# A change to a kernel

A Trainium2 kernel in raw Bass. Each change is traced through the code before it is run; then its result is given, and at the end why.

## The inputs

From the reference program:

~~~python
kernel_name = 'mk_adaln_attn_ffn_d1_seqx_r8_04c0f9'
~~~

The reference program's inputs, by name, type and shape:

~~~text
x: float32 [8, 128, 128]
itok_B_0_63: int32 [8]
condB_zX: float32 [8]
condB_zY: float32 [8]
condB_zR: float32 [8]
L0_cond_W: float32 [64, 128, 128]
L0_cond_b: float32 [64, 128]
L0_attn_Wq: float32 [128, 128]
L0_attn_bq: float32 [128]
L0_attn_Wk: float32 [128, 128]
L0_attn_bk: float32 [128]
L0_attn_Wv: float32 [128, 128]
L0_attn_bv: float32 [128]
L0_attn_Wo: float32 [128, 128]
L0_attn_bo: float32 [128]
L0_attn_Wq_lsr: float32 [16, 8, 32]
L0_attn_Wk_lsr: float32 [16, 8, 32]
L0_ffn_Wg: float32 [128, 8]
L0_ffn_W1: float32 [8, 128, 256]
L0_ffn_W2: float32 [8, 128, 256]
L0_ffn_W3: float32 [8, 256, 128]
~~~

## The kernel

This version passes the check below. Parts that the changes do not touch are left out, as marked.

~~~python
import concourse.bass as bass
from concourse import mybir
from contextlib import ExitStack
def adaln_attention_reaction_moe(
    nc: bass.Bass,
    x: bass.AP,
    category: bass.AP,
    coef_x: bass.AP,
    coef_y: bass.AP,
    coef_r: bass.AP,
    cond_w: bass.AP,
    cond_b: bass.AP,
    wq: bass.AP,
    bq: bass.AP,
    wk: bass.AP,
    bk: bass.AP,
    wv: bass.AP,
    bv: bass.AP,
    wo: bass.AP,
    bo: bass.AP,
    wq_lsr: bass.AP,
    wk_lsr: bass.AP,
# ... lines 23 to 27 left out
):
# ... lines 29 to 33 left out
    ALU = mybir.AluOpType
    ACT = mybir.ActivationFunctionType
    AX = mybir.AxisListType.X
    B, T, D = x.shape
    CATS = cond_w.shape[0]
    H, DH, RANK = wq_lsr.shape
    E, _, HID = w1.shape
    PAIRS = B // 2
    HALF = B // 2
    QR = 4
    QC = H // QR
    STEPS = 2 * B
    TOPK = 2
    SCALE = float(RANK) ** -0.5
    MASKED = -1e30
    REGION = B * T + 2 * T
    FIRST = 8
    MORE = 9
    TILES = FIRST + E + MORE
    ROWS = E * REGION + (MORE + 1) * T
    PARTS = 16
    PART = ROWS // PARTS
    BLANK_P = 120
    LINES = TOPK * B * T
    NOWHERE = 1 << 20
    PAY = D + 2
    GROUP = 4
    SIZES = [1, 1, 2, 4, 2, 4, 2, 3, 3, 3]
    GROUPS = len(SIZES)
    UNIT = [(0, 2), (2, 2), (4, 2), (6, 1), (7, 1)]
# ... lines 64 to 66 left out
    with ctx:
        def sb(name, shape, dt=F32):
            return ctx.enter_context(nc.sbuf_tensor(name, shape, dt))
        def pb(name, n=512):
            return ctx.enter_context(nc.psum_tensor(name, [128, n], F32))
        def sem(name):
            return ctx.enter_context(nc.semaphore(name))
# ... lines 74 to 124 left out
        w12_lo = sb("w12_lo", [D, E, 2 * HID], F32R)
        coef = sb("coef", [T, 2, B])
        xT = sb("xT", [D, B, T])
        hT = sb("hT", [D, B, T])
# ... lines 129 to 142 left out
        yT = sb("yT", [128, 2, T])
        x1 = sb("x1", [T, B, D + 2])
        side_sum = sb("side_sum", [T, 2, D])
        react = sb("react", [T, 2, D])
# ... lines 147 to 197 left out
        sorted_du = nc.dram_tensor("sorted_du", [ROWS, PAY], F32).ap()
        blank_rows = nc.dram_tensor("blank_rows", [PART, PAY], F32).ap()
        y_lines = nc.dram_tensor("y_lines", [LINES, D], F32).ap()
# ... lines 201 to 240 left out
        wk_mm = sem("wk_mm")
        wk_cp = sem("wk_cp")
        cols_cp = sem("cols_cp")
        cast_done = sem("cast_done")
        onehot_done = sem("onehot_done")
        cb_mm = sem("cb_mm")
        cb_cp = sem("cb_cp")
        coef_done = sem("coef_done")
        hi_done = sem("hi_done")
        lo_done = sem("lo_done")
        xbo_done = sem("xbo_done")
        xT_mm = sem("xT_mm")
        xT_cp = [sem("xT_cp0"), sem("xT_cp1")]
        hT_mm = sem("hT_mm")
        hT_cp = sem("hT_cp")
        q_mm = sem("q_mm")
        q_cp = sem("q_cp")
        k_mm = sem("k_mm")
        k_low = sem("k_low")
        k_high = sem("k_high")
        v_mm = sem("v_mm")
        v_cp = sem("v_cp")
        bv_mm = sem("bv_mm")
        bias_done = sem("bias_done")
        s_done = sem("s_done")
        max_done = sem("max_done")
        exp_done = sem("exp_done")
        pT_done = sem("pT_done")
        pT_cp = [sem("pT_cp0"), sem("pT_cp1")]
        av_done = sem("av_done")
        inv_done = sem("inv_done")
        inv_spread = sem("inv_spread")
        invT_mm = sem("invT_mm")
        pair_cp = sem("pair_cp")
        yT_cp = sem("yT_cp")
        o_done = sem("o_done")
        x1_done = sem("x1_done")
        x1_edges = sem("x1_edges")
        lap_done = sem("lap_done")
        side_done = sem("side_done")
        react_done = sem("react_done")
        rx_done = sem("rx_done")
        dup_done = sem("dup_done")
        du_done = sem("du_done")
        duT_mm = sem("duT_mm")
        lg_mm = sem("lg_mm")
        lg_cp = sem("lg_cp")
        top_done = sem("top_done")
        index_done = sem("index_done")
        index_f = sem("index_f")
        chosen_done = sem("chosen_done")
        gap_done = sem("gap_done")
        gap_tanh = sem("gap_tanh")
        pay_du = sem("pay_du")
        pay_gate = sem("pay_gate")
        pos_mm = sem("pos_mm")
        place_mul = sem("place_mul")
        place_sum = sem("place_sum")
        placed = sem("placed")
        count_cp = sem("count_cp")
        base_done = sem("base_done")
        table_step = sem("table_step")
        experts_known = sem("experts_known")
        rows_known = sem("rows_known")
        du_out = [sem("du_out0"), sem("du_out1")]
        x_in = [sem(f"x_in{g}") for g in range(GROUPS)]
        x_tr = sem("x_tr")
        x_hi = sem("x_hi")
        x_lo = sem("x_lo")
        uv_done = sem("uv_done")
        tanh_done = sem("tanh_done")
        silu_done = sem("silu_done")
        hid_done = sem("hid_done")
        turned = sem("turned")
        turn_cp = sem("turn_cp")
        y_done = sem("y_done")
        y_cp = sem("y_cp")
# ... lines 318 to 322 left out
        def s_bank(n, i):
            return ps_s[n % 2][:, 512 * i:512 * i + 512]
        def uv_bank(t):
            return ps_s[(t + 1) % 2][:, 0:512]
        x_bank = ps_s[0][:, 512:1024]
        def turned_x_bank(g):
            return ps_t[:, 256:384] if g == 1 else x_bank
        def turn_bank(t):
            return (ps_s[1][:, 512:768], ps_t[:, 0:256])[t % 2]
        y_bank = ps_t[:, 512:640]
        def tail_bank(u):
            return (ps_u, ps_u, ps_u, ps_s[0], ps_m)[u]
        def choice_bank(p):
            return ps_m if p == PAIRS - 1 else ps_u
        def inv_bank(u):
            return ps_s[1][:, 768:896] if u == 4 else ps_t[:, 512:512 + T * UNIT[u][1]]
        def inverse_step(u):
            return (5, 9, 13, 15)[u]
        def invT_copied(u):
            return (1, 3, 5, 6, 8)[u]
        def duT_copied(p):
            return (2, 4, 7, 9)[p]
        def units_of(p):
            return (1, 2, 3, 5)[p]
        def second_half_by_act(n):
            return n % 2 == 0 and n >= 6
        def first_tile(g):
            return sum(SIZES[:g])
        def group_of(t):
            return max(g for g in range(GROUPS) if first_tile(g) <= t)
        SECOND = group_of(FIRST)
        def turn_after(g):
            return first_tile(g) - 2
        def batches(u):
            return slice(UNIT[u][0], UNIT[u][0] + UNIT[u][1])
        def slots_of(u):
            return slice(UNIT[u][0] % 2, UNIT[u][0] % 2 + UNIT[u][1])
        def terms(u):
            if u < 3:
                return [part[:, slots_of(u), :] for part in (side_sum, react, react_x, du_part)]
            return [hT[:, 2 * i:2 * i + 2, :][:, slots_of(u), :] for i in range(4)]
        def y_tile(t):
            return xT[:, B - 1, :] if t == TILES - 1 else ring[:, t, :]
        def load_line(queue, p):
            queue.wait_ge(y_out[0], 16 * (FIRST + E))
            if p >= PAIRS // 2:
                queue.wait_ge(y_out[1], 16 * MORE)
                queue.wait_ge(res_done, p - 1)
            queue.dma_start(line[:, 2 * (p % 2):2 * (p % 2) + 2, :, :].rearrange("t b k d -> t b (k d)"),
                            y_lines[2 * TOPK * T * p:2 * TOPK * T * (p + 1), :]
                            .rearrange("(b t k) d -> t b (k d)", b=2, k=TOPK)).then_inc(line_in[p], 16)
        def store(queue, p):
            queue.wait_ge(res_done, p + 1)
            queue.dma_start(out[2 * p:2 * p + 2].rearrange("b t d -> t b d"), result[:, 2 * p:2 * p + 2, :])\
                 .then_inc(out_done, 16)
        def x_tile(t):
            return x_tiles[:, t, :]
        block = ctx.enter_context(nc.Block())
        @block.sync
        def _(sp):
            def gather_weights(batches):
                for b in batches:
                    cat = sp.value_load(cat_row[0:1, b:b + 1], min_val=0, max_val=CATS - 1)
                    sp.dma_start(cond_w_sb[:, b, :], cond_w[bass.ds(cat, 1), :, :].rearrange("a d h -> (a d) h"))\
                      .then_inc(in_cond_w[b], 16)
            def tile_rows(first, n):
                return [sp.value_load(row_tab[0:1, t:t + 1], min_val=0, max_val=ROWS - T)
                        for t in range(first, first + n)]
            def load_tile(t, row):
                sp.dma_start(x_tile(t), sorted_du[bass.ds(row, T), :]).then_inc(x_in[group_of(t)], 16)
# ... lines 393 to 430 left out
        def _(pool):
# ... lines 432 to 467 left out
            def second_difference():
                pool.memset(stencil[:, :], 0.0).then_inc(c_stencil, 1)
                for n, (first, size, base, value) in enumerate(
                        [(0, T, 0, -2.0), (0, T, 1, 1.0), (0, T, -1, 1.0), (0, 1, -1, 2.0), (T - 1, 1, 2 - T, 2.0)]):
                    pool.wait_ge(c_stencil, n + 1)
                    cells = stencil[:, first:first + size]
                    pool.affine_select(out=cells, in_=cells, compare_op=ALU.not_equal, fill=value,
                                       base=base, pattern=[[-1, size]], channel_multiplier=1).then_inc(c_stencil, 1)
            def empty_rows():
                pool.memset(blank, 0.0).then_inc(c_fill, 1)
                pool.wait_ge(c_fill, 1)
                pool.iota(blank[:, :, D:D + 1].bitcast(I32).rearrange("p j a -> p (j a)"), pattern=[[0, PART // BLANK_P]],
                          base=NOWHERE, channel_multiplier=0).then_inc(c_fill, 1)
# ... lines 481 to 506 left out
            def add_output_bias(half):
                pool.wait_ge(in_x[half], 16)
                part = slice(HALF * half, HALF * half + HALF)
                pool.tensor_tensor(xbo_all[:, part, :], x_nat[:, part, :],
                                   bo_rows[:, :].rearrange("t (a d) -> t a d", a=1).to_broadcast([T, HALF, D]),
                                   ALU.add).then_inc(xbo_done, 1)
            def round_w12(q):
                if q == 0:
                    pool.wait_ge(in_w12[0], 16)
                    pool.wait_ge(in_w12[1], 16)
                for e in (2 * q, 2 * q + 1):
                    for i in range(2):
                        last = pool.tensor_copy(w12_hi[:, e, HID * i:HID * i + HID], w12_nat[:, e, i, :])
                last.then_inc(hi_done, 1)
            def rest_of_w12(e):
                pool.wait_ge(hi_done, e // 2 + 1)
                for i in range(2):
                    last = pool.tensor_tensor(w12_lo[:, e, HID * i:HID * i + HID], w12_nat[:, e, i, :],
                                              w12_hi[:, e, HID * i:HID * i + HID].bitcast(F32), ALU.subtract)
                last.then_inc(lo_done, 1)
            def split_w12(q):
                round_w12(q)
                rest_of_w12(2 * q)
                rest_of_w12(2 * q + 1)
            def late_slots():
                pool.wait_ge(k_low, 2)
                for i in range(QC):
                    last = pool.tensor_scalar(k_slot[:, HALF:B, i, :], k_raw[:, :, :], slot_rows[:, i:i + 1], None, ALU.mult)
                last.then_inc(k_high, 1)
            def channel_terms(u):
                here = batches(u)
                sides, reacts, reacts_x, _ = terms(u)
                pool.wait_ge(x1_done, u + 1)
                pool.tensor_copy(x1[:, here, 0:D + 2:D + 1], x1[:, here, 2:D:D - 3]).then_inc(x1_edges, 1)
                if u in (1, 2):
                    pool.wait_ge(du_done, u)
                for i, b in enumerate(range(here.start, here.stop)):
                    last = pool.tensor_scalar(reacts[:, i, :], x1[:, b, 1:D + 1], coef[:, 0, b:b + 1],
                                              coef[:, 1, b:b + 1], ALU.mult, ALU.add)
                last.then_inc(react_done, 1)
                pool.wait_ge(x1_edges, u + 1)
                pool.tensor_tensor(sides, x1[:, here, 0:D], x1[:, here, 2:D + 2], ALU.add).then_inc(side_done, 1)
                pool.wait_ge(react_done, u + 1)
                pool.tensor_tensor(reacts_x, reacts, x1[:, here, 1:D + 1], ALU.mult).then_inc(rx_done, 1)
            def repeat_du(u):
                pool.wait_ge(du_done, u + 1)
                pool.tensor_copy(pay[:, batches(u), 1, 0:D], pay[:, batches(u), 0, 0:D]).then_inc(pay_du, 1)
            def carry_gates(p):
                pool.wait_ge(gap_tanh, p + 1)
                for k, sign in enumerate((0.25, -0.25)):
                    last = pool.tensor_scalar(pay[:, 2 * p:2 * p + 2, k, D + 1:D + 2],
                                              gap_t[:, :].rearrange("t (b a) -> t b a", a=1),
                                              sign, 0.25, ALU.mult, ALU.add)
                last.then_inc(pay_gate, 1)
            def send_tokens(p):
                pool.wait_ge(placed, p + 1)
                pool.wait_ge(pay_du, units_of(p))
                pool.wait_ge(pay_gate, p + 1)
                for b in range(2):
                    for k in range(TOPK):
                        pool.indirect_dma_start(
                            out=sorted_du, out_offset=bass.IndirectOffsetOnAxis(
                                ap=place_i[:, p, 2 * b + k:2 * b + k + 1], axis=0),
                            in_=pay[:, 2 * p + b, k, :], in_offset=None).then_inc(du_out[p // 2], 16)
            def return_tile(t):
                pool.wait_ge(y_cp, t + 1)
                pool.indirect_dma_start(
                    out=y_lines, out_offset=bass.IndirectOffsetOnAxis(
                        ap=x_tile(t)[:, D:D + 1].bitcast(I32), axis=0),
                    in_=y_tile(t), in_offset=None, bounds_check=LINES - 1, oob_is_err=False).then_inc(y_out[0 if t < FIRST + E else 1], 16)
            second_difference()
            empty_rows()
            routing_constants()
            pool.wait_ge(bias_done, 1)
            add_output_bias(0)
            split_w12(0)
            late_slots()
            split_w12(1)
            round_w12(2)
            channel_terms(0)
            add_output_bias(1)
            repeat_du(0)
            rest_of_w12(4)
            carry_gates(0)
            rest_of_w12(5)
            split_w12(3)
            channel_terms(1)
            pool.wait_ge(fill_out, 16)
            pool.wait_ge(c_lines, TOPK)
            send_tokens(0)
            repeat_du(1)
            carry_gates(1)
            send_tokens(1)
            channel_terms(2)
            channel_terms(3)
            channel_terms(4)
            carry_gates(2)
            send_tokens(2)
            carry_gates(3)
            send_tokens(3)
            for t in range(TILES):
                return_tile(t)
        @block.scalar
        def _(act):
            for i, w in enumerate((wq_lsr, wk_lsr)):
                act.dma_start(lsr_nat[:, i, :], w.rearrange("h d r -> (h d) r")).then_inc(in_lsr, 16)
            act.dma_start(wk_nat[:, :], wk).then_inc(in_wk, 16)
            act.dma_start(proj_w[:, 0, :], wq).then_inc(in_proj, 16)
            act.dma_start(proj_w[:, 1, :], wv).then_inc(in_proj, 16)
            act.wait_ge(in_cat, 16)
            for b in range(2, HALF):
                cat = act.value_load(cat_row[0:1, b:b + 1], min_val=0, max_val=CATS - 1)
                act.dma_start(cond_w_sb[:, b, :], cond_w[bass.ds(cat, 1), :, :].rearrange("a d h -> (a d) h"))\
                   .then_inc(in_cond_w[b], 16)
            def copy_q(half):
                bank = ps_u[:, :] if half else ps_s[0][:, 512:1024]
                act.wait_ge(q_mm, half + 1)
                nc.scalar.activation(qT[:, HALF * half:HALF * half + HALF, :],
                                     bank.rearrange("h (b t) -> h b t", b=HALF), ACT.Identity,
                                     bias=bq_slot[:, 0:1]).then_inc(q_cp, 1)
            def slots():
                act.wait_ge(k_mm, 2)
                for i in range(QC):
                    last = nc.scalar.activation(k_slot[:, 2:HALF, i, :], ps_t[:, 0:256].rearrange("h (b t) -> h b t", t=T),
                                                ACT.Identity, bias=bk_slot[:, i:i + 1], scale=slot_rows[:, i:i + 1])
                last.then_inc(k_high, 1)
            def spread_inverses(b):
                act.wait_ge(inv_done, b + 1)
                if b >= 2:
                    act.wait_ge(invT_mm, b // 2)
                nc.scalar.activation(inv_rep[:, b % 2, :].rearrange("i (h d) -> i h d", d=DH),
                                     inv_sum[:, b, :].rearrange("i (h a) -> i h a", a=1).to_broadcast([T, H, DH]), ACT.Copy)\
                    .then_inc(inv_spread, 1)
            def copy_probsT_half(n, i):
                act.wait_ge(pT_done, 2 * n + 1 + i)
                act.wait_ge(av_done, n - 1)
                nc.scalar.activation(probsT[:, n % 2, QC * i:QC * i + QC, :],
                                     ps_t[:, 512 * i:512 * i + 512].rearrange("j (c i) -> j c i", c=QC), ACT.Copy)\
                    .then_inc(pT_cp[i], 1)
            def first_residual(u):
                act.wait_ge(o_done, u + 1)
                nc.scalar.activation(x1[:, batches(u), 1:D + 1], tail_bank(u)[:, 0:T].rearrange("t (b d) -> t b d", b=1),
                                     ACT.Copy).then_inc(x1_done, 1)
            def repeat_du(u):
                act.wait_ge(du_done, u + 1)
                nc.scalar.activation(pay[:, batches(u), 1, 0:D], pay[:, batches(u), 0, 0:D], ACT.Copy).then_inc(pay_du, 1)
            def copy_v():
                act.wait_ge(v_mm, 1)
                act.wait_ge(c_zero, 1)
                nc.scalar.activation(
                    v_pad[:, 0:HALF * QC, :].rearrange("j n (r x) -> j n r x", x=32 + DH)[:, :, :, 0:DH],
                    ps_s[1][:, 0:512].rearrange("j (n r d) -> j n r d", r=QR, d=DH), ACT.Copy).then_inc(v_cp, 1)
            def exps(n, first, end):
                b, z = n // 2, n % 2
                for i in range(first, end):
                    if i % QC == 0:
                        act.wait_ge(max_done, 2 * n + i // QC + 1)
                    if i == 0 and n >= 3:
                        act.wait_ge(pT_done, 2 * (n - 2))
                    h = QC * (i % QC) + 2 * z + i // QC
                    last = nc.scalar.activation(probs[:, n % 3, i, :], ps_s[z][:, T * i:T * i + T], ACT.Exp,
                                                bias=neg_max[:, z, i:i + 1], accum_out=row_sum[:, b, h:h + 1])
                if end == 2 * QC:
                    last.then_inc(exp_done, 1)
            def copy_invT(u):
                act.wait_ge(invT_mm, u + 1)
                if u:
                    act.wait_ge(yT_cp, min(u, 3))
                nc.scalar.activation(invT[:, slots_of(u), :], inv_bank(u).rearrange("h (b i) -> h b i", i=T), ACT.Copy)\
                    .then_inc(pair_cp, 1)
            def copy_duT(p):
                act.wait_ge(duT_mm, p + 1)
                nc.scalar.activation(duT, choice_bank(p)[:, 0:256].rearrange("d (b s) -> d b s", b=2), ACT.Copy)\
                    .then_inc(pair_cp, 1)
            def tanh_gap(p):
                act.wait_ge(gap_done, p + 1)
                if p:
                    act.wait_ge(pay_gate, p)
                nc.scalar.activation(gap_t[:, :], gap[:, :], ACT.Tanh, scale=0.5).then_inc(gap_tanh, 1)
            def round_x(g):
                act.wait_ge(x_tr, g + 1)
                if g >= 2:
                    act.wait_ge(uv_done, first_tile(g - 1))
                n = SIZES[g]
                nc.scalar.activation(duT_hi[:, g % 2, 0:n, :],
                                     turned_x_bank(g)[:, 0:T * n].rearrange("d (n s) -> d n s", n=n),
                                     ACT.Copy).then_inc(x_hi, 1)
            def tanh_tile(t):
                act.wait_ge(uv_done, t + 1)
                if t >= 2:
                    act.wait_ge(silu_done, t - 1)
                nc.scalar.activation(tanh_u[:, t % 2, :], uv_bank(t)[:, 0:HID], ACT.Tanh, scale=0.5)\
                    .then_inc(tanh_done, 1)
            def copy_turned(t):
                act.wait_ge(turned, t + 1)
                if t >= 2:
                    act.wait_ge(y_done, t - 1)
                nc.scalar.activation(hiddenT[:, t % 2, :, :], turn_bank(t).rearrange("h (c s) -> h c s", c=2), ACT.Copy)\
                    .then_inc(turn_cp, 1)
            def weigh_tile(t):
                act.wait_ge(y_done, t + 1)
                nc.scalar.activation(y_tile(t), y_bank, ACT.Copy, scale=x_tile(t)[:, D + 1:D + 2])\
                    .then_inc(y_cp, 1)
            act.dma_start(proj_w[:, 2, :], wo).then_inc(in_wo, 16)
            act.wait_ge(c_id, 2)
            nc.scalar.activation(ident_b[:, :], ident[:, :], ACT.Copy).then_inc(c_id, 1)
            act.wait_ge(xT_mm, 2)
            nc.scalar.activation(xT[:, HALF:B, :], ps_s[0][:, 512:1024].rearrange("d (b t) -> d b t", b=HALF), ACT.Copy)\
                .then_inc(xT_cp[1], 1)
            act.wait_ge(cols_cp, 2)
            act.wait_ge(c_slots, 1)
            copy_q(0)
            slots()
            copy_v()
            for n in range(STEPS):
                if n == 1:
                    copy_q(1)
                if n % 4 == 0 and n >= 8:
                    copy_duT((n - 8) // 4)
                if n % 4 == 1 and n >= 9:
                    tanh_gap((n - 9) // 4)
                if n % 4 == 1 and n >= 5:
                    copy_invT((n - 5) // 4)
                if n == STEPS - 1:
                    copy_invT(3)
                exps(n, 0, QC)
                if n % 4 == 3 and n < STEPS - 1:
                    spread_inverses((n - 3) // 2)
                if n == STEPS - 2:
                    spread_inverses(B - 2)
                if n % 4 == 0 and n >= 4:
                    spread_inverses((n - 4) // 2 + 1)
                if n >= 2 and second_half_by_act(n - 2):
                    copy_probsT_half(n - 2, 1)
                exps(n, QC, 2 * QC)
            copy_probsT_half(STEPS - 2, 1)
            copy_duT(2)
            copy_probsT_half(STEPS - 1, 0)
            spread_inverses(B - 1)
            first_residual(3)
            copy_invT(4)
            repeat_du(2)
            tanh_gap(2)
            round_x(0)
            first_residual(4)
            round_x(1)
            repeat_du(3)
            tanh_tile(0)
            copy_duT(3)
            round_x(2)
            for t in range(1, TILES + 2):
                if t == 2:
                    tanh_gap(3)
                if t < TILES and t != FIRST:
                    tanh_tile(t)
                if t == 1:
                    repeat_du(4)
                if t >= 2:
                    weigh_tile(t - 2)
                if t - 1 < TILES:
                    copy_turned(t - 1)
                if t == FIRST:
                    round_x(SECOND)
                    tanh_tile(t)
                for g in range(3, GROUPS):
                    if g != SECOND and t == turn_after(g):
                        round_x(g)
            load_line(act, 3)
            store(act, 3)
        @block.vector
        def _(dve):
            def row_max(n, i):
                dve.wait_ge(s_done, n + 1)
                nc.vector.tensor_reduce(neg_max[:, n % 2, QC * i:QC * i + QC],
                                        s_bank(n, i).rearrange("i (c j) -> i c j", c=QC), AX, ALU.max, negate=True)\
                    .then_inc(max_done, 1)
            def copy_probsT_half(n, i):
                dve.wait_ge(pT_done, 2 * n + 1 + i)
                if n >= 2:
                    dve.wait_ge(av_done, n - 1)
                nc.vector.tensor_copy(probsT[:, n % 2, QC * i:QC * i + QC, :],
                                      ps_t[:, 512 * i:512 * i + 512].rearrange("j (c i) -> j c i", c=QC)).then_inc(pT_cp[i], 1)
            def slots():
                dve.wait_ge(k_mm, 1)
                for i in range(QC):
                    last = nc.vector.tensor_scalar(k_slot[:, 0:2, i, :], ps_s[0][:, 0:256].rearrange("h (b t) -> h b t", t=T),
                                                   bk_fold[:, 0:1], slot_rows[:, i:i + 1], ALU.add, ALU.mult)
                last.then_inc(k_low, 1)
            def late_keys():
                dve.wait_ge(k_mm, 3)
                nc.vector.tensor_scalar(k_raw[:, :, :], ps_u[:, :].rearrange("h (b t) -> h b t", t=T), bk_fold[:, 0:1],
                                        None, ALU.add).then_inc(k_low, 1)
            def bias_h(half):
                bank = ps_u[:, :] if half else ps_s[1][:, 512:1024]
                dve.wait_ge(hT_mm, half + 1)
                part = slice(HALF * half, HALF * half + HALF)
                nc.vector.tensor_tensor(hT[:, part, :], bank.rearrange("d (b t) -> d b t", b=HALF),
                                        cond_bias[:, part].rearrange("d (b a) -> d b a", a=1)
                                        .to_broadcast([D, HALF, T]), ALU.add).then_inc(hT_cp, 1)
            def late_values():
                dve.wait_ge(v_mm, 2)
                nc.vector.tensor_copy(
                    v_pad[:, HALF * QC:2 * HALF * QC, :].rearrange("j n (r x) -> j n r x", x=32 + DH)[:, :, :, 0:DH],
                    ps_u[:, :].rearrange("j (n r d) -> j n r d", r=QR, d=DH)).then_inc(v_cp, 1)
            def invert_sums(b):
                dve.wait_ge(exp_done, 2 * b + 2)
                nc.vector.reciprocal(inv_sum[:, b, :], row_sum[:, b, :]).then_inc(inv_done, 1)
            def norm_y(u):
                here = slots_of(u)
                dve.wait_ge(av_done, 2 * batches(u).stop)
                dve.wait_ge(pair_cp, invT_copied(u))
                if u:
                    dve.wait_ge(o_done, min(u, 3))
                nc.vector.tensor_tensor(yT[:, here, :],
                                        ps_m[:, T * here.start:T * here.stop].rearrange("h (b i) -> h b i", i=T),
                                        invT[:, here, :], ALU.mult).then_inc(yT_cp, 1)
            def first_residual(u):
                here, n = batches(u), UNIT[u][1]
                dve.wait_ge(o_done, u + 1)
                dve.wait_ge(xbo_done, here.start // HALF + 1)
                nc.vector.tensor_tensor(x1[:, here, 1:D + 1], tail_bank(u)[:, 0:T * n].rearrange("t (b d) -> t b d", b=n),
                                        xbo_all[:, here, :], ALU.add).then_inc(x1_done, 1)
            def diffuse_along(u):
                sides, _, reacts_x, parts = terms(u)
                dve.wait_ge(side_done, u + 1)
                dve.wait_ge(rx_done, u + 1)
                for i, b in enumerate(range(batches(u).start, batches(u).stop)):
                    last = nc.vector.scalar_tensor_tensor(parts[:, i, :], sides[:, i, :], coef_rows[:, 0, b:b + 1],
                                                          reacts_x[:, i, :], ALU.mult, ALU.add)
                last.then_inc(dup_done, 1)
            def diffuse(u):
                parts = terms(u)[3]
                dve.wait_ge(lap_done, u + 1)
                dve.wait_ge(dup_done, u + 1)
                for i, b in enumerate(range(batches(u).start, batches(u).stop)):
                    last = nc.vector.scalar_tensor_tensor(pay[:, b, 0, 0:D], tail_bank(u)[:, D * i:D * i + D],
                                                          coef_rows[:, 1, b:b + 1], parts[:, i, :], ALU.mult, ALU.add)
                last.then_inc(du_done, 1)
            def rank_experts(p):
                dve.wait_ge(lg_mm, p + 1)
                nc.vector.tensor_copy(logits[:, :, :], choice_bank(p)[:, 0:2 * E].rearrange("t (b e) -> t b e", b=2))
                for b in range(2):
                    last = nc.vector.max(top8[:, b, :], choice_bank(p)[:, E * b:E * b + E])
                last.then_inc(top_done, 1)
                dve.wait_ge(top_done, p + 1)
                if p:
                    dve.wait_ge(gap_tanh, p)
                nc.vector.tensor_tensor(gap[:, :].rearrange("t (b a) -> t b a", a=1), top8[:, :, 0:1],
                                        top8[:, :, 1:2], ALU.subtract).then_inc(gap_done, 1)
                for b in range(2):
                    last = nc.vector.max_index(top_i[:, b, :], top8[:, b, :], logits[:, b, :])
                last.then_inc(index_done, 1)
                dve.wait_ge(index_done, p + 1)
                nc.vector.tensor_copy(top_f[:, :, :], top_i[:, :, 0:2]).then_inc(index_f, 1)
                dve.wait_ge(index_f, p + 1)
                nc.vector.tensor_tensor(chosen_b[:, p, :, :], expert_f[:, :, :],
                                        top_f[:, :, :].rearrange("t b (k a) -> t (b k) a", a=1)
                                        .to_broadcast([T, 4, E]), ALU.is_equal).then_inc(chosen_done, 1)
            def find_places(p):
                dve.wait_ge(pos_mm, p + 1)
                if p % 2:
                    nc.vector.tensor_reduce(count[:, p // 2, :],
                                            choice_bank(p)[0:1, 4 * E:12 * E].rearrange("a (m e) -> a e m", e=E),
                                            AX, ALU.add).then_inc(count_cp, 1)
                nc.vector.tensor_tensor(place[:, :, :], choice_bank(p)[:, 0:4 * E].rearrange("t (m e) -> t m e", e=E),
                                        chosen_b[:, p, :, :], ALU.mult).then_inc(place_mul, 1)
                dve.wait_ge(place_mul, p + 1)
                nc.vector.tensor_reduce(place_f[:, :], place[:, :, :], AX, ALU.add).then_inc(place_sum, 1)
                dve.wait_ge(place_sum, p + 1)
                nc.vector.tensor_copy(place_i[:, p, :], place_f[:, :]).then_inc(placed, 1)
            def rate_tiles():
                dve.wait_ge(count_cp, 1)
                dve.wait_ge(c_route_f, 5)
                nc.vector.scalar_tensor_tensor(over[:, :, :], count[:, 0:1, :].to_broadcast([1, HALF, E]), 32.0,
                                               off_f[:, :, :], ALU.mult, ALU.subtract).then_inc(table_step, 1)
                nc.vector.tensor_tensor(behind[:, :], base_f[:, 0, :], count[:, 0, :], ALU.add).then_inc(table_step, 1)
                dve.wait_ge(table_step, 1)
                nc.vector.scalar_tensor_tensor(rated[:, :, :], over[:, :, :], 32.0 * T, order_f[:, :, :],
                                               ALU.min, ALU.subtract).then_inc(table_step, 1)
            def choose_tiles():
                dve.wait_ge(table_step, 3)
                nc.vector.max(best[:, :], rated[:, :, :].rearrange("a i e -> a (i e)")).then_inc(table_step, 1)
                dve.wait_ge(table_step, 4)
                nc.vector.max_index(best_i[:, :], best[:, :], rated[:, :, :].rearrange("a i e -> a (i e)"))\
                    .then_inc(table_step, 1)
            def tabulate_first():
                dve.wait_ge(table_step, 5)
                nc.vector.tensor_copy(best_f[:, :], best_i[:, :]).then_inc(table_step, 1)
                nc.vector.tensor_scalar(expert_tab[:, 0:FIRST], best_i[:, :].bitcast(I32), E - 1, None, ALU.bitwise_and)\
                    .then_inc(experts_known, 1)
                dve.wait_ge(experts_known, 1)
                nc.vector.tensor_scalar(far[:, :], expert_tab[:, 0:FIRST], float(REGION - T // E), None, ALU.mult)\
                    .then_inc(table_step, 1)
                dve.wait_ge(table_step, 7)
                nc.vector.scalar_tensor_tensor(row_tab[:, 0:FIRST], best_f[:, :], float(T // E), far[:, :],
                                               ALU.mult, ALU.add).then_inc(rows_known, 1)
            def count_first():
                nc.vector.tensor_scalar(taken[:, :, :], rated[:, :, :], best[:, FIRST - 1:FIRST], None, ALU.is_ge)\
                    .then_inc(table_step, 1)
                dve.wait_ge(table_step, 8)
                nc.vector.tensor_reduce(n_taken[:, :], taken[:, :, :].rearrange("a i e -> a e i"), AX, ALU.add)\
                    .then_inc(table_step, 1)
            def what_first_leave():
                dve.wait_ge(table_step, 9)
                nc.vector.scalar_tensor_tensor(front[:, 0:E], n_taken[:, :], float(T), base_f[:, 0, :], ALU.mult, ALU.add)\
                    .then_inc(table_step, 1)
                dve.wait_ge(table_step, 10)
                nc.vector.tensor_tensor(base_f[:, 1, :], behind[:, :], front[:, 0:E], ALU.max).then_inc(base_done, 1)
            def tabulate_second():
                nc.vector.tensor_copy(row_tab[:, FIRST:FIRST + E], front[:, 0:E]).then_inc(rows_known, 1)
            def what_is_apart():
                dve.wait_ge(base_done, 1)
                nc.vector.tensor_tensor(left[:, :], base_f[:, 1, :], front[:, 0:E], ALU.subtract).then_inc(table_step, 1)
                nc.vector.tensor_tensor(apart[:, :], front[:, 1:E + 1], front[:, 0:E], ALU.subtract).then_inc(table_step, 1)
                nc.vector.tensor_scalar(step_on[:, E:E + 1], front[:, 0:1], float(T), None, ALU.add).then_inc(table_step, 1)
            def count_more():
                dve.wait_ge(count_cp, 2)
                dve.wait_ge(table_step, 13)
                nc.vector.tensor_tensor(rest[:, :], left[:, :], count[:, 1, :], ALU.add).then_inc(table_step, 1)
                dve.wait_ge(table_step, 14)
                nc.vector.tensor_tensor(full[:, :, :], starts_f[:, :, :],
                                        rest[:, :].rearrange("a (e i) -> a e i", i=1).to_broadcast([1, E, B - 1]),
                                        ALU.is_lt).then_inc(table_step, 1)
                dve.wait_ge(table_step, 15)
                nc.vector.tensor_reduce(n_tiles[:, :], full[:, :, :], AX, ALU.add).then_inc(table_step, 1)
                dve.wait_ge(table_step, 16)
                nc.vector.tensor_tensor(up_to[:, :, :], upto[:, :, :],
                                        n_tiles[:, :].rearrange("a (i e) -> a i e", i=1).to_broadcast([1, E, E]),
                                        ALU.mult).then_inc(table_step, 1)
                nc.vector.scalar_tensor_tensor(step_on[:, 0:E], n_tiles[:, :], -float(T), apart[:, :], ALU.mult, ALU.add)\
                    .then_inc(table_step, 1)
            def tabulate_more():
                dve.wait_ge(table_step, 17)
                nc.vector.tensor_reduce(last_tile[:, :], up_to[:, :, :], AX, ALU.add).then_inc(table_step, 1)
                dve.wait_ge(table_step, 19)
                nc.vector.tensor_tensor(passed[:, :, 0:E], tile_f[:, :, :],
                                        last_tile[:, :].rearrange("a (i e) -> a i e", i=1).to_broadcast([1, MORE, E]),
                                        ALU.is_ge).then_inc(table_step, 1)
                dve.wait_ge(table_step, 20)
                nc.vector.tensor_reduce(n_passed[:, :], passed[:, :, 0:E], AX, ALU.add).then_inc(table_step, 1)
                nc.vector.tensor_tensor(gone[:, :, :], passed[:, :, :],
                                        step_on[:, :].rearrange("a (i e) -> a i e", i=1).to_broadcast([1, MORE, E + 1]),
                                        ALU.mult).then_inc(table_step, 1)
            def tabulate_last():
                dve.wait_ge(table_step, 21)
                nc.vector.tensor_scalar(expert_tab[:, FIRST + E:TILES], n_passed[:, :], float(E - 1), None, ALU.min)\
                    .then_inc(experts_known, 1)
                dve.wait_ge(table_step, 22)
                nc.vector.tensor_reduce(rows_gone[:, :], gone[:, :, :], AX, ALU.add).then_inc(table_step, 1)
                dve.wait_ge(table_step, 23)
                nc.vector.scalar_tensor_tensor(row_tab[:, FIRST + E:TILES], tile_f[:, :, 0], float(T), rows_gone[:, :],
                                               ALU.mult, ALU.add).then_inc(rows_known, 1)
            def rest_of_x(g):
                n = SIZES[g]
                dve.wait_ge(x_hi, g + 1)
                nc.vector.tensor_tensor(duT_lo[:, g % 2, 0:n, :],
                                        turned_x_bank(g)[:, 0:T * n].rearrange("d (n s) -> d n s", n=n),
                                        duT_hi[:, g % 2, 0:n, :].bitcast(F32), ALU.subtract).then_inc(x_lo, 1)
            def silu(t):
                dve.wait_ge(tanh_done, t + 1)
                nc.vector.scalar_tensor_tensor(silu_u[:, t % 2, :], tanh_u[:, t % 2, :], 1.0, uv_bank(t)[:, 0:HID],
                                               ALU.add, ALU.mult).then_inc(silu_done, 1)
            def gate_hidden(t):
                dve.wait_ge(silu_done, t + 1)
                if t >= 2:
                    dve.wait_ge(turned, t - 1)
                nc.vector.tensor_tensor(hidden[:, t % 2, :], silu_u[:, t % 2, :], uv_bank(t)[:, HID:2 * HID], ALU.mult)\
                    .then_inc(hid_done, 1)
            def add_lines(p):
                b = 2 * (p % 2)
                dve.wait_ge(line_in[p], 16)
                nc.vector.tensor_tensor(partial[:, b:b + 2, :], x1[:, 2 * p:2 * p + 2, 1:D + 1],
                                        line[:, b:b + 2, 0, :], ALU.add).then_inc(part_done, 1)
                dve.wait_ge(part_done, p + 1)
                nc.vector.tensor_tensor(result[:, 2 * p:2 * p + 2, :], partial[:, b:b + 2, :],
                                        line[:, b:b + 2, 1, :], ALU.add).then_inc(res_done, 1)
            nc.vector.memset(v_pad[:, :, :], 0.0).then_inc(c_zero, 1)
            dve.wait_ge(c_id, 2)
# ... lines 985 to 1006 left out
            nc.vector.scalar_tensor_tensor(
                fold[:, :].rearrange("k (h d) -> k h d", h=H), ps_t[:, 0:128].rearrange("k (h d) -> k h d", h=H), SCALE,
                head_rows[:, :, :].rearrange("k x (y a) -> k (x y) a", a=1).to_broadcast([128, H, DH]), ALU.mult, ALU.mult).then_inc(fold_cp, 1)
            dve.wait_ge(cb_mm, 1)
            nc.vector.tensor_copy(cond_bias[:, :], ps_m[:, 0:B]).then_inc(cb_cp, 1)
            nc.vector.tensor_reduce(slot_rows[:, :], head_rows[:, :, :], AX, ALU.add)\
                .then_inc(c_slots, 1)
            dve.wait_ge(cb_cp, 1)
# ... lines 1015 to 1020 left out
            dve.wait_ge(wk_cp, 2)
            nc.vector.tensor_scalar(bk_slot[:, :], slot_rows[:, :], bk_fold[:, 0:1], None, ALU.mult).then_inc(cols_cp, 1)
            slots()
            dve.wait_ge(wo_tr, 1)
            nc.vector.tensor_copy(proj_wT[:, 2, :], ps_m[:, 128:256]).then_inc(wo_cp, 1)
            def add_bias():
                dve.wait_ge(bv_mm, 1)
                dve.wait_ge(in_rows, 16)
                nc.vector.tensor_tensor(bo_rows[:, :], bo_rows[:, :], ps_m[:, 256:384], ALU.add).then_inc(bias_done, 1)
            def prepare_coefficients():
                dve.wait_ge(in_coef, 48)
                nc.vector.tensor_scalar(coef[:, 0, :], coef_rows[:, 2, :], -1.0, None, ALU.mult).then_inc(coef_done, 1)
                nc.vector.scalar_tensor_tensor(coef[:, 1, :], coef_rows[:, 0, :], -2.0, coef_rows[:, 2, :],
                                               ALU.mult, ALU.add).then_inc(coef_done, 1)
            for m in range(STEPS):
                if m % 4 == 0 and m >= 8:
# ... lines 1037 to 1046 left out
                    tabulate_first()
                row_max(m, 0)
                if m % 4 == 2 and m >= 6:
                    norm_y((m - 6) // 4)
                row_max(m, 1)
                if m == 0:
                    bias_h(1)
                    add_bias()
                if m == 1:
                    prepare_coefficients()
                if m == 2:
                    late_keys()
                if m % 4 == 1 and m >= 9:
                    find_places((m - 9) // 4)
                if m % 4 == 2:
                    invert_sums((m - 2) // 2)
                if m % 4 == 0 and m >= 4:
                    invert_sums((m - 4) // 2 + 1)
                if m >= 2:
                    copy_probsT_half(m - 2, 0)
                if m % 4 == 2 and m >= 6:
                    first_residual((m - 6) // 4)
                if m >= 2 and not second_half_by_act(m - 2):
                    copy_probsT_half(m - 2, 1)
            diffuse_along(2)
            diffuse(2)
            copy_probsT_half(STEPS - 2, 0)
            norm_y(3)
            invert_sums(B - 1)
            count_first()
            what_first_leave()
            copy_probsT_half(STEPS - 1, 1)
            rank_experts(2)
            norm_y(4)
            find_places(2)
            diffuse_along(3)
            diffuse(3)
            rest_of_x(0)
            diffuse_along(4)
            diffuse(4)
            rest_of_x(1)
            silu(0)
            gate_hidden(0)
            rank_experts(3)
            rest_of_x(2)
            for t in range(1, TILES):
                if t == FIRST:
                    rest_of_x(SECOND)
                silu(t)
                if t == 1:
                    find_places(3)
                gate_hidden(t)
                if t == 3:
                    tabulate_second()
                if t == 4:
                    what_is_apart()
                if t == 5:
                    count_more()
                if t == 6:
                    tabulate_more()
                if t == 7:
                    tabulate_last()
                if t in (TILES - 4, TILES - 2):
                    add_lines((t - TILES + 4) // 2)
                for g in range(3, GROUPS):
                    if g != SECOND and t == turn_after(g):
                        rest_of_x(g)
            add_lines(2)
            add_lines(3)
        @block.tensor
        def _(pe):
            mm = nc.tensor.matmul
            def transpose_x(half):
                pe.wait_ge(in_x[half], 16)
                for b in range(HALF):
                    last = nc.tensor.transpose(ps_s[0][:, 512 * half + T * b:512 * half + T * b + T],
                                               x_nat[:, HALF * half + b, :], ident[:, :])
                last.then_inc(xT_mm, 1)
            def condition(half):
                pe.wait_ge(xT_cp[half], 1)
                bank = ps_u[:, :] if half else ps_s[1][:, 512:1024]
                for b in range(HALF):
                    pe.wait_ge(in_cond_w[HALF * half + b], 16)
                    last = mm(bank[:, T * b:T * b + T], cond_w_sb[:, HALF * half + b, :],
                              xT[:, HALF * half + b, :], start=True, stop=True)
                last.then_inc(hT_mm, 1)
            def project_q(half):
                pe.wait_ge(hT_cp, half + 1)
                bank = ps_u[:, :] if half else ps_s[0][:, 512:1024]
                mm(bank, proj_wT[:, 0, :], hT[:, HALF * half:HALF * half + HALF, :],
                   start=True, stop=True).then_inc(q_mm, 1)
            def project_k(first, n, bank):
                mm(bank, wkT[:, :], hT[:, first:first + n, :], start=True, stop=True).then_inc(k_mm, 1)
            def project_v(half):
                bank = ps_u[:, :] if half else ps_s[1][:, 0:512]
                if half:
                    pe.wait_ge(k_low, 2)
                for b in range(HALF):
                    last = mm(bank[:, D * b:D * b + D], hT[:, HALF * half + b, :], proj_wT[:, 1, :],
                              start=True, stop=True)
                last.then_inc(v_mm, 1)
# ... lines 1148 to 1171 left out
            def transpose_probs_half(n, i):
                pe.wait_ge(exp_done, n + 1)
                if n == 0:
                    pe.wait_ge(k_high, 1)
                else:
                    pe.wait_ge(pT_cp[i], n)
                for u in range(4):
                    if i == 1 and n == inverse_step(u) - 2:
                        pe.wait_ge(pair_cp, invT_copied(u))
                for c in range(QC * i, QC * i + QC):
                    last = nc.tensor.transpose(ps_t[:, T * c:T * c + T], probs[:, n % 3, c, :], ident[:, :])
                last.then_inc(pT_done, 1)
# ... lines 1184 to 1200 left out
            def transpose_inverses(u):
                pe.wait_ge(inv_spread, batches(u).stop)
                if u == 4:
                    pe.wait_ge(exp_done, STEPS)
                else:
                    pe.wait_ge(pT_cp[1], inverse_step(u) - 2)
                for i, b in enumerate(range(batches(u).start, batches(u).stop)):
                    last = nc.tensor.transpose(inv_bank(u)[:, T * i:T * i + T], inv_rep[:, b % 2, :], ident[:, :])
                last.then_inc(invT_mm, 1)
            def project_out(u):
                pe.wait_ge(yT_cp, u + 1)
                for i, b in enumerate(range(batches(u).start, batches(u).stop)):
                    last = mm(tail_bank(u)[:, D * i:D * i + D], yT[:, b % 2, :], proj_wT[:, 2, :], start=True, stop=True)
                last.then_inc(o_done, 1)
            def start_residual(u):
                if u == 3:
                    pe.wait_ge(exp_done, STEPS - 1)
                    pe.wait_ge(xbo_done, 2)
                else:
                    pe.wait_ge(yT_cp, u + 1)
                mm(tail_bank(u)[:, 0:D], ident[:, :], xbo_all[:, UNIT[u][0], :], start=True, stop=False)
            def end_residual(u):
                pe.wait_ge(yT_cp, u + 1)
                mm(tail_bank(u)[:, 0:D], yT[:, UNIT[u][0] % 2, :], proj_wT[:, 2, :], start=False, stop=True)\
                    .then_inc(o_done, 1)
            def laplace_tokens(u):
                pe.wait_ge(x1_done, u + 1)
                mm(tail_bank(u)[:, 0:T * UNIT[u][1]], stencil[:, :], x1[:, batches(u), 1:D + 1], start=True, stop=True)\
                    .then_inc(lap_done, 1)
            def transpose_du(p):
                pe.wait_ge(du_done, units_of(p))
                for b in range(2):
                    last = nc.tensor.transpose(choice_bank(p)[:, T * b:T * b + T], pay[:, 2 * p + b, 0, 0:D], ident[:, :])
                last.then_inc(duT_mm, 1)
            def score_experts(p):
                pe.wait_ge(pair_cp, duT_copied(p))
                for b in range(2):
                    last = mm(choice_bank(p)[:, E * b:E * b + E], duT[:, b, :], w_gate_sb[:, :], start=True, stop=True)
                last.then_inc(lg_mm, 1)
# ... lines 1240 to 1247 left out
                def everywhere(q, i, first):
                    mm(into[:, first:4, :], ones_b[:, :],
                       chosen_b[:, q, i:i + 1, :].to_broadcast([T, 4 - first, E]),
                       start=False, stop=False, skip_group_check=True)
# ... lines 1252 to 1262 left out
            def turn_x(g):
                pe.wait_ge(x_in[g], 16 * SIZES[g])
                if g == 0:
                    pe.wait_ge(exp_done, STEPS - 1)
                elif g == 1:
                    pe.wait_ge(pT_cp[0], STEPS)
                else:
                    pe.wait_ge(x_lo, g)
                for i in range(SIZES[g]):
                    last = nc.tensor.transpose(turned_x_bank(g)[:, T * i:T * i + T], x_tile(first_tile(g) + i)[:, 0:D],
                                               ident[:, :])
                last.then_inc(x_tr, 1)
            def load_expert(t):
                if FIRST <= t < FIRST + E:
                    return t - FIRST
                if t in (0, FIRST + E):
                    pe.wait_ge(experts_known, 2 if t else 1)
                return pe.value_load(expert_tab[0:1, t:t + 1], min_val=0, max_val=E - 1)
            def of_expert(e):
                return slice(e, e + 1) if isinstance(e, int) else bass.ds(e, 1)
# ... lines 1283 to 1301 left out
            def turn_hidden(t):
                pe.wait_ge(hid_done, t + 1)
                if t == 0:
                    pe.wait_ge(pair_cp, invT_copied(4))
                if t == 1:
                    pe.wait_ge(pT_cp[0], STEPS)
                if t >= 2:
                    pe.wait_ge(turn_cp, t - 1)
                for c in range(2):
                    last = nc.tensor.transpose(turn_bank(t)[:, T * c:T * c + T], hidden[:, t % 2, 128 * c:128 * c + 128],
                                               ident[:, :])
                last.then_inc(turned, 1)
            def expert_down(t, e):
                pe.wait_ge(turn_cp, t + 1)
                if t:
                    pe.wait_ge(y_cp, t)
                for c in range(2):
                    last = mm(y_bank, hiddenT[:, t % 2, c, :],
                              w3_sb[:, of_expert(e), c, :].rearrange("h a d -> h (a d)"), start=c == 0, stop=c == 1)
                last.then_inc(y_done, 1)
            def keep_busy(n, bank):
                for _ in range(n):
                    nc.tensor.transpose(bank[:, 0:128], ident[:, :], ident[:, :])
# ... lines 1325 to 1463 left out
_INS = ["x", "itok_B_0_63", "condB_zX", "condB_zY", "condB_zR", "L0_cond_W", "L0_cond_b", "L0_attn_Wq", "L0_attn_bq",
        "L0_attn_Wk", "L0_attn_bk", "L0_attn_Wv", "L0_attn_bv", "L0_attn_Wo", "L0_attn_bo", "L0_attn_Wq_lsr",
        "L0_attn_Wk_lsr", "L0_ffn_Wg", "L0_ffn_W1", "L0_ffn_W2", "L0_ffn_W3"]
_OUT = ((8, 128, 128), "float32")
def kernel(**inputs):
# ... lines 1469 to 1474 left out
    for name in _INS:
        a = _np.ascontiguousarray(inputs[name])
        arrays[f"in_{name}_dram"] = a
        args.append(nc.dram_tensor(f"in_{name}_dram", a.shape, _mybir.dt.from_np(a.dtype), kind="ExternalInput").ap())
    shape, dtype = _OUT
    args.append(nc.dram_tensor("out_dram", shape, _mybir.dt.from_np(_np.dtype(dtype)), kind="ExternalOutput").ap())
# ... lines 1481 to 1484 left out
~~~

## The check

Each version is built for the chip and then run in the instruction-level simulator with its race detector on. The run must end, and the outputs must be finite and agree with the reference within bounds. A version can fail by a data race, a semaphore race, a deadlock, NaN or inf, wrong values, a read of memory that it has not written, or a refusal by the build. The simulator fills memory that was never written with NaN and refuses most reads of bytes that still belong to an earlier tile.

## Change 1, to the kernel above

~~~diff
--- before.py
+++ after.py
@@ -276,6 +276,8 @@
         o_done = sem("o_done")
         x1_done = sem("x1_done")
         x1_edges = sem("x1_edges")
+        last_edges = sem("last_edges")
+        last_react = sem("last_react")
         lap_done = sem("lap_done")
         side_done = sem("side_done")
         react_done = sem("react_done")
@@ -599,7 +601,6 @@
             send_tokens(1)
             channel_terms(2)
             channel_terms(3)
-            channel_terms(4)
             carry_gates(2)
             send_tokens(2)
             carry_gates(3)
@@ -650,6 +651,13 @@
             def repeat_du(u):
                 act.wait_ge(du_done, u + 1)
                 nc.scalar.activation(pay[:, batches(u), 1, 0:D], pay[:, batches(u), 0, 0:D], ACT.Copy).then_inc(pay_du, 1)
+            def last_reaction():
+                u, b = 4, UNIT[4][0]
+                act.wait_ge(x1_done, u + 1)
+                nc.scalar.activation(x1[:, batches(u), 0:D + 2:D + 1], x1[:, batches(u), 2:D:D - 3], ACT.Copy)\
+                    .then_inc(last_edges, 1)
+                nc.scalar.activation(terms(u)[1], x1[:, batches(u), 1:D + 1], ACT.Identity,
+                                     bias=coef[:, 1, b:b + 1], scale=coef[:, 0, b:b + 1]).then_inc(last_react, 1)
             def copy_v():
                 act.wait_ge(v_mm, 1)
                 act.wait_ge(c_zero, 1)
@@ -749,6 +757,7 @@
             tanh_gap(2)
             round_x(0)
             first_residual(4)
+            last_reaction()
             round_x(1)
             repeat_du(3)
             tanh_tile(0)
@@ -826,6 +835,14 @@
                 dve.wait_ge(xbo_done, here.start // HALF + 1)
                 nc.vector.tensor_tensor(x1[:, here, 1:D + 1], tail_bank(u)[:, 0:T * n].rearrange("t (b d) -> t b d", b=n),
                                         xbo_all[:, here, :], ALU.add).then_inc(x1_done, 1)
+            def last_terms():
+                u = 4
+                sides, reacts, reacts_x, _ = terms(u)
+                dve.wait_ge(last_edges, 1)
+                nc.vector.tensor_tensor(sides, x1[:, batches(u), 0:D], x1[:, batches(u), 2:D + 2], ALU.add)\
+                    .then_inc(side_done, 1)
+                dve.wait_ge(last_react, 1)
+                nc.vector.tensor_tensor(reacts_x, reacts, x1[:, batches(u), 1:D + 1], ALU.mult).then_inc(rx_done, 1)
             def diffuse_along(u):
                 sides, _, reacts_x, parts = terms(u)
                 dve.wait_ge(side_done, u + 1)
@@ -1082,6 +1099,7 @@
             diffuse_along(3)
             diffuse(3)
             rest_of_x(0)
+            last_terms()
             diffuse_along(4)
             diffuse(4)
             rest_of_x(1)
~~~

### Trace

1. The diff, in order.
   - Two semaphores are added, `last_edges` and `last_react`.
   - Pool loses `channel_terms(4)`.
   - ScalarE gets `last_reaction`: it writes `x1[:, 7:8]` edge columns and `terms(4)[1]`, and reads `coef`.
   - It is called after `first_residual(4)` and before `round_x(1)`.
   - VectorE gets `last_terms`: it writes sides and reacts_x of unit 4, and increments `side_done` and `rx_done`.
   - It is called after `rest_of_x(0)` and before `diffuse_along(4)`.

2. Which bytes does unit 4 use? `UNIT[4]` is (7, 1), so `batches(4)` is 7:8 and `slots_of(4)` is 1:2. With u >= 3, `terms` takes `hT[:, 2*i:2*i+2, :][:, 1:2, :]`, giving hT batches 1 (sides), 3 (reacts), 5 (reacts_x) and 7 (parts). Unit 3 has slots 0:1, hence batches 0, 2, 4 and 6. The two units are disjoint, so VectorE's and ScalarE's unit 4 writes cannot hit what Pool or VectorE still uses for unit 3.

3. Are earlier readers of hT finished? The q, k and v projections read hT. They precede the output projections. ScalarE has waited `o_done` at 5 in `first_residual(4)`, an increment by a much later matmul, and the Trainium skill page on TensorE states that matmuls start and complete in program order. VectorE has passed `s_done` up to 16 in `row_max`, and the scores use the q and k results; the second v projection was met by `v_mm` at 2 in `late_values` or its left-out call position, and `av_done` in `norm_y(4)` is later still. No live read remains.

4. Edge copy on ScalarE. D is 128. The source `2:D:D-3` is 2:128:125, columns 2 and 127. The destination `0:D+2:D+1` is 0:130:129, columns 0 and 129. Both have shape [128, 1, 2], fp32 SBUF, starting at partition 0, with aligned starts. Values sit in columns 1 to 128, so this is the same reflected edge as before. Input and output columns do not overlap.

5. Is ScalarE's read of x1 ordered behind its own write? `first_residual(4)` writes columns 1 to 128 with `.then_inc(x1_done, 1)`, and `last_reaction` begins with `act.wait_ge(x1_done, u + 1)`, that is 5. The increments are VectorE for units 0, 1, 2 and ScalarE for units 3, 4, five in all. The value 5 cannot be reached without unit 4, so the same-engine read-after-write is closed by a real wait.

6. The second activation: out `terms(4)[1]` [128, 1, 128], in `x1[:, 7:8, 1:129]`, Identity with bias `coef[:, 1, 7:8]` and scale `coef[:, 0, 7:8]`, both [128, 1] pointer operands. The skill page on ScalarE gives `func(scale * in + bias)` with such operands. Pool computed x1 times coef row 0, plus row 1. The roles match; only a fused rounding differs, in the last bit. It reads columns 1 to 128, not the edges, so it needs no wait on `last_edges`.

7. Who writes `coef`, and is ScalarE ordered behind it? `prepare_coefficients` runs on VectorE at m == 1. `x1_done` at 5 needs VectorE's `first_residual(2)` at m == 14, a later instruction of a strict FIFO engine; `max_done` waits in `exps` for n up to 15 are also later than m == 1. The coefficient writes are complete before the read, although `coef_done` is not waited for here.

8. VectorE `last_terms`. `dve.wait_ge(last_edges, 1)` is met only by the edge copy, which sits behind ScalarE's `x1_done` wait, so interior and edge columns are both visible. Sides reads columns 0:128 and 2:130. Then `last_react` at 1 covers hT batch 3, and reacts_x goes to hT batch 5. Sides and reacts_x do not feed each other. Two SBUF inputs in each operation start at partition 0, the same quadrant.

9. Can the shared counts be misread? Pool now brings `side_done` and `rx_done` to 4. VectorE adds the fifth. Could VectorE's increment stand in for Pool's unit 3 at `diffuse_along(3)`? That function waits for 4 on both and is issued before `last_terms` on VectorE, so the fifth increment follows it. `diffuse_along(4)` then waits for 5 on both, which only the two new operations provide; this also covers the VectorE read-after-write.

10. `react_done` and `x1_edges` now stop at 4. Printed waits on them are only inside `channel_terms`, where the largest is u + 1 = 4 for unit 3. No printed wait asks for 5.

11. Waits removed from Pool: `x1_done` 5, `x1_edges` 5, `react_done` 5. Did later Pool work lean on them? `carry_gates(2)` waits `gap_tanh` 3 and writes pay column 129. `send_tokens(2)` waits `placed` 3, `pay_du` 3 and `pay_gate` 3. `send_tokens(3)` waits `placed` 4, `pay_du` 5 and `pay_gate` 4; `pay_du` 5 requires ScalarE's `repeat_du(4)` after `du_done` 5. Each DMA's payload keeps its own guards. `return_tile` waits `y_cp`.

12. Deadlock? VectorE in `last_terms` needs ScalarE through `last_reaction`. ScalarE before it needs: `gap_done` 3 from `rank_experts(2)`, earlier on VectorE; `x_tr` 1 for `round_x(0)`, which VectorE's `rest_of_x(0)` already demands; `o_done` 5, which needs `yT_cp` 5 from `norm_y(4)`, earlier on VectorE. `norm_y(4)` needs `pair_cp` 8, from `copy_invT(4)`, earlier on ScalarE. `last_reaction` itself waits only for `x1_done` 5. Formerly unit 4 also hung on `first_residual(4)`, so no edge points backwards. `round_x(1)` follows and waits for nothing produced after `diffuse(4)` in the printed code. Pool, with fewer waits, reaches `carry_gates(2)` no later; that feeds `tanh_gap(3)` through `pay_gate` 3.

13. PE's `laplace_tokens(4)` reads x1 columns 1 to 128 behind `x1_done` 5; ScalarE writes only columns 0 and 129 then. Read beside read of x1, which is in SBUF, is harmless here. `add_lines(3)` also reads only columns 1 to 128. No PSUM bank is touched by the added instructions.

14. Weighing: each new read has a writer and a wait, counts remain unambiguous, and the order of engines has no cycle. The riskiest access is VectorE's read of ScalarE's edge columns beside the split ownership of `side_done`; `dve.wait_ge(last_edges, 1)` and the earlier waits of `diffuse_along(3)` close both. The remaining risk lies in unprinted waits and in a last-bit change near a routing tie. The forecast is a pass.

Verdict before the run: it passes the check (chance of passing: 91 in 100).

### Result

The version passed the check. It also gave the right result on a Trainium2 chip.

## Why change 1 passed

A near version failed with a semaphore race:

~~~text
SemaphoreRace: Activation (I-1172) increments semaphore 184:x1_edges from 4 to 5 and is not ordered after Pool (I-728)'s wait for it >= 4, which can be met by Pool (I-725) (incremented it to 4) and also by this update: on hardware the wait may pass after either.
~~~

From that version to this one:

~~~diff
--- before.py
+++ after.py
@@ -277,4 +277,6 @@
         x1_done = sem("x1_done")
         x1_edges = sem("x1_edges")
+        last_edges = sem("last_edges")
+        last_react = sem("last_react")
         lap_done = sem("lap_done")
         side_done = sem("side_done")
@@ -654,7 +656,7 @@
                 act.wait_ge(x1_done, u + 1)
                 nc.scalar.activation(x1[:, batches(u), 0:D + 2:D + 1], x1[:, batches(u), 2:D:D - 3], ACT.Copy)\
-                    .then_inc(x1_edges, 1)
+                    .then_inc(last_edges, 1)
                 nc.scalar.activation(terms(u)[1], x1[:, batches(u), 1:D + 1], ACT.Identity,
-                                     bias=coef[:, 1, b:b + 1], scale=coef[:, 0, b:b + 1]).then_inc(react_done, 1)
+                                     bias=coef[:, 1, b:b + 1], scale=coef[:, 0, b:b + 1]).then_inc(last_react, 1)
             def copy_v():
                 act.wait_ge(v_mm, 1)
@@ -837,8 +839,8 @@
                 u = 4
                 sides, reacts, reacts_x, _ = terms(u)
-                dve.wait_ge(x1_edges, u + 1)
+                dve.wait_ge(last_edges, 1)
                 nc.vector.tensor_tensor(sides, x1[:, batches(u), 0:D], x1[:, batches(u), 2:D + 2], ALU.add)\
                     .then_inc(side_done, 1)
-                dve.wait_ge(react_done, u + 1)
+                dve.wait_ge(last_react, 1)
                 nc.vector.tensor_tensor(reacts_x, reacts, x1[:, batches(u), 1:D + 1], ALU.mult).then_inc(rx_done, 1)
             def diffuse_along(u):
~~~

The near version broke on the shared counter. In `channel_terms(3)` Pool still runs `pool.wait_ge(x1_edges, u + 1)`, a wait for 4, met by its own fourth increment. In the near version ScalarE's edge copy for unit 4 raised `x1_edges` from 4 to 5. ScalarE had waited only for `x1_done`, which says nothing about Pool having passed that wait or having made its own fourth increment; the message names this pair (I-1172 against I-728). `react_done` had the same form in the lines that differ, so it was likely the next report; the message does not name it.

Here the copy ends in `.then_inc(last_edges, 1)` and the reaction in `.then_inc(last_react, 1)`. Each has one producer, one increment and one VectorE wait for 1. With Pool's `channel_terms(4)` gone, `x1_edges` and `react_done` have only Pool's four increments.

`side_done` and `rx_done` do change producer, safely: VectorE passes the waits for 4 in `diffuse_along(3)` before `last_terms` adds the fifth, and Pool has no printed wait on them.

The data are ordered by `act.wait_ge(x1_done, u + 1)`, `dve.wait_ge(last_edges, 1)` and `dve.wait_ge(last_react, 1)`. The rule is that an increment able to meet a wait that did not count it must be ordered after that wait or after the increments that the wait counted; the message reports an increment ordered after neither. What the near version does on a chip: not run.

The trace in hindsight. The forecast was right. Step 9 applied the deciding test to `side_done` and `rx_done`, placing the fifth increment after VectorE's waits for 4. Step 10 found that `x1_edges` and `react_done` stop at 4, but asked only whether a wait for 5 remained; it did not say that a ScalarE fifth increment would race with Pool's wait for 4, which is what the two new semaphores avert. Step 3 leans in part on the left-out call of `late_values`; steps 10 and 12 limit themselves to printed waits, and step 14 names the unprinted ones as a remaining risk. The pass settles for the simulator that no left-out wait hangs and that values stay within bounds; the chip run showed the right result there.

To carry over. When one unit's work moves to another engine, check for every counter it used whether any engine still waits on an earlier value, and whether the new engine's increment is ordered after that wait or after the increments that it counted; a wait on the data's own semaphore need not give either order.
